# A change to a kernel

A Trainium2 kernel in raw Bass. Each change is traced through the code before it is run; then its result is given, and at the end why.

## The inputs

From the reference program:

~~~python
kernel_name = 'mk_xattn_ffn_d1_seqx_r4_1a51a3'
~~~

The reference program's inputs, by name, type and shape:

~~~text
x: float32 [4, 512, 512]
ctx_2048: float32 [4, 512, 512]
L0_xattn_Wh: float32 [4, 128, 128]
L0_xattn_wg_w: float32 [512, 512]
L0_xattn_wo_w: float32 [512, 512]
L0_xattn_gn_gamma: float32 [512]
L0_xattn_gn_beta: float32 [512]
L0_ffn_Wg: float32 [16, 512]
L0_ffn_W1: float32 [16, 352, 512]
L0_ffn_W3: float32 [16, 352, 512]
L0_ffn_W2: float32 [16, 512, 352]
L0_ffn_Ws1: float32 [704, 512]
L0_ffn_Ws3: float32 [704, 512]
L0_ffn_Ws2: float32 [512, 704]
~~~

## The kernel

This version passes the check below. Parts that the changes do not touch are left out, as marked.

~~~python
from contextlib import ExitStack
import concourse.bass as bass
from concourse import mybir
ALU = mybir.AluOpType
ACT = mybir.ActivationFunctionType
F32 = mybir.dt.float32
F32R = mybir.dt.float32r
BF16 = mybir.dt.bfloat16
I32 = mybir.dt.int32
U32 = mybir.dt.uint32
AX = mybir.AxisListType.X
P = 128
B, S, D = 4, 512, 512
H, HD = 4, 128
KT = D // P
ST = S // P
Q = 32
NQ = P // Q
TOK = B * S
NT = TOK // P
E, G, TOPG, TOPK = 16, 4, 2, 4
EG = E // G
INTER = 352
IC = 3
N_SHARED = 2
XR = 4
XG = 4
GR = 4
NW = E + N_SHARED
W13 = KT * 2 * INTER
WCOL = W13 + IC * D
NR = TOK * TOPK // P + E
NRP = NR + 4
PIECE = 2 * WCOL // NT
LN_EPS, GN_EPS = 1e-5, 1e-3
SENTINEL = -9.0
C_ID, C_UP, C_ONE = 0, 128, 256
C_IOTA, C_CAP, C_LT, C_LG, C_TILE, C_KDEC = 384, 400, 416, 672, 688, 768
C_EPS = 784
C_ALL = 786
HC_W, HC_WT = TOK, TOK + HD
HCOL = TOK + 2 * HD
AT_OFF = [0, 512, 896, 1152]
AT_COL = 1280
def pipeline(eng, tiles, parts, ramp=2, ring=2, each_pass=None):
    most = max(a for a, _ in parts)
    least = min(a for a, _ in parts)
    lo = min(max(0, ramp - least), tiles)
    hi = max(lo, tiles - max(0, most))
    hi -= (hi - lo) % ring
    def peeled(s):
        for ahead, fn in parts:
            t = s + ahead
            if 0 <= t < tiles:
                fn(t, t % ring, t // ring)
    for s in range(-max(0, most), lo):
        peeled(s)
    with eng.Fori(0, (hi - lo) // ring) as j:
        if each_pass:
            each_pass(j)
        for u in range(ring):
            for ahead, fn in parts:
                t = lo + u + ahead
                fn(ring * j + t, t % ring, j + t // ring)
    for s in range(hi, tiles - min(0, least)):
        peeled(s)
def xattn_moe(nc, x, heads, wg, wo, gn, wr, wexp, tables, qdecay, out):
    outer = ExitStack()
    with outer:
        def psum(name, shape, dt):
            return outer.enter_context(nc.psum_tensor(name, shape, dt))
        def sem(name):
            return outer.enter_context(nc.semaphore(name))
        def keep(name, shape, dt):
            return outer.enter_context(nc.sbuf_tensor(name, shape, dt))
# ... lines 76 to 79 left out
        x1 = res[:, :].rearrange("p (t n) -> p t n", t=NT)
        raw = keep("raw", [P, 2, WCOL], F32)
# ... lines 82 to 84 left out
        with ExitStack() as front:
            wg_hi = front.enter_context(nc.sbuf_tensor("wg_hi", [P, KT, D], F32R))
            wg_lo = front.enter_context(nc.sbuf_tensor("wg_lo", [P, KT, D], F32R))
        with ExitStack() as early:
            def sb1(name, shape, dt):
                return early.enter_context(nc.sbuf_tensor(name, shape, dt))
# ... lines 91 to 104 left out
        with ExitStack() as front:
            xn_hi = front.enter_context(nc.sbuf_tensor("xn_hi", [P, 2, KT, P], F32R))
            xn_lo = front.enter_context(nc.sbuf_tensor("xn_lo", [P, 2, KT, P], F32R))
        with ExitStack() as mid:
            def sb2(name, shape, dt):
                return mid.enter_context(nc.sbuf_tensor(name, shape, dt))
# ... lines 111 to 126 left out
        def sb3(name, shape, dt):
            return keep(name, shape, dt)
# ... lines 129 to 132 left out
        hx = sb3("hx", [P, IC * P], F32)
        hhi = sb3("hhi", [P, IC * P], F32R)
        hlo = sb3("hlo", [P, IC * P], F32R)
        ysb = sb3("ysb", [P, 2, D], F32)
        scat = sb3("scat", [P, XR, D], F32)
        gath = raw[:, :, :].rearrange("p a n -> p (a n)")[:, 0:GR * TOPK * D].rearrange("p (r k n) -> p r k n", r=GR, k=TOPK)
        osb = sb3("osb", [P, 2, D], F32)
        rmax = sb3("rmax", [P, 2, NT], F32)
        score = sb3("score", [P, NT, E], F32)
        gsc = sb3("gsc", [P, NT, G], F32)
        gcmp = sb3("gcmp", [P, 2, NT, G * G], F32)
        gkeep = sb3("gkeep", [P, NT, G], F32)
        masked = sb3("masked", [P, NT, E], F32)
        top8 = sb3("top8", [P, NT, 8], F32)
# ... lines 147 to 151 left out
        tcmp = sb3("tcmp", [P, E * E], F32)
        ntile = sb3("ntile", [P, 2, E], F32)
        slot = sb3("slot", [P, NT * E], F32)
        pick = sb3("pick", [P, NT, TOPK * E], F32)
        slotf = sb3("slotf", [P, NT * TOPK], F32)
        sloti = sb3("sloti", [P, NT * TOPK], I32)
        slotc = sb3("slotc", [P, XR, TOPK], I32)
        ecmp = sb3("ecmp", [1, NR, E], F32)
        tabf = sb3("tabf", [1, NRP + E], F32)
        order = sb3("order", [1, NRP + E], I32)
        packf = sb3("packf", [1, NR // XG], F32)
        packed = sb3("packed", [1, NR // XG], I32)
        ps = psum("ps", [P, 8, 512], F32)
        gate_d = nc.dram_tensor("gate_d", [TOK, D], F32, kind="Internal").ap()
        xn_d = nc.dram_tensor("xn_d", [TOK, D], F32, kind="Internal").ap()
        xslot_d = nc.dram_tensor("xslot_d", [NR * P, D], F32, kind="Internal").ap()
        yslot_d = nc.dram_tensor("yslot_d", [NR * P, D], F32, kind="Internal").ap()
# ... lines 169 to 186 left out
        o_normed, o_gamma, o_beta, gated = (sem(n) for n in ("o_normed", "o_gamma", "o_beta", "gated"))
        a_tr, a_xT, a_mm = (sem(n) for n in ("a_tr", "a_xT", "a_mm"))
        x1_ready, l_stats, l_aggr, l_std, l_rstd, xn_ready = (sem(n) for n in ("x1_ready", "l_stats", "l_aggr", "l_std", "l_rstd", "xn_ready"))
        b_tr, b_xT, r_mm, r_ready = (sem(n) for n in ("b_tr", "b_xT", "r_mm", "r_ready"))
        xn_stored = [sem(f"xn_stored{p}") for p in range(2)]
        rt, rt_exp, rt_sel, rt_mm, rt_slots, rt_done = (sem(n) for n in ("rt", "rt_exp", "rt_sel", "rt_mm", "rt_slots", "rt_done"))
        raw_loaded = [sem(f"raw_loaded{p}") for p in range(2)]
        first_hi, first_lo, w_hi = (sem(n) for n in ("first_hi", "first_lo", "w_hi"))
        w13_ready, w2_ready = sem("w13_ready"), sem("w2_ready")
# ... lines 196 to 199 left out
        silu, h_ready, h_tr, h_hi, h_lo, h_pad = (sem(n) for n in ("silu", "h_ready", "h_tr", "h_hi", "h_lo", "h_pad"))
        mm2 = sem("mm2")
        y_out = sem("y_out")
        y_stored = [sem(f"y_stored{p}") for p in range(2)]
        scat_loaded = [sem(f"scat_loaded{r}") for r in range(XR)]
        scattered = [sem(f"scattered{r}") for r in range(XR)]
        slotc_ready = sem("slotc_ready")
        gathered = [sem(f"gathered{r}") for r in range(GR)]
        comb = sem("comb")
        out_stored = [sem(f"out_stored{p}") for p in range(2)]
        block = outer.enter_context(nc.Block())
        def hold(eng, sem, value):
            if type(value) is not int:
                value = eng.snap(eng.to_reg(value))
            eng.wait_ge(c_loaded, 16)
            eng.wait_ge(sem, value)
        def rows(dram, t):
            return dram[bass.ds(t * P, P), :]
        @block.sync
        def _(sp):
            sp.dma_start(xq[:, 0, :], rows(x, 0)).then_inc(x_loaded[0], 16)
            sp.dma_start(const[:, :], tables).then_inc(c_loaded, 16)
            sp.dma_start(xq[:, 1, :], rows(x, 1)).then_inc(x_loaded[1], 16)
            sp.dma_start(wg_sb[:, :, :], wg.rearrange("(k p) n -> p k n", p=P)).then_inc(w1_loaded, 16)
            def load_x(t, r, turn):
                if type(t) is int and t < 2:
                    return
                sp.wait_ge(s1_tr, t + 1)
                sp.dma_start(xq[:, r, :], rows(x, t)).then_inc(x_loaded[r], 16)
            def store_gate(t, r, turn):
                p = r % 2
                sp.wait_ge(s1_gate, 2 + t + 1)
                sp.dma_start(rows(gate_d, t), gate_out[:, p, :]).then_inc(gate_stored[p], 16)
            pipeline(sp, NT, [(3, load_x), (-1, store_gate)], ring=XR)
            sp.dma_start(wo_sb[:, :, :], wo.rearrange("(k p) n -> p k n", p=P)).then_inc(w3_loaded, 16)
            sp.dma_start(gn_sb[:, :, :], gn[None, :, :].to_broadcast([P, 2, D])).then_inc(w3_loaded, 16)
            sp.dma_start(wr_sb[:, :, :], wr.rearrange("(k p) n -> p k n", p=P)).then_inc(w3_loaded, 16)
            sp.wait_ge(zero_ready, 1)
            for c in range(NR // 8):
                sp.dma_start(xslot_d[c * 8 * P:(c + 1) * 8 * P, :].rearrange("(p r) n -> p r n", p=P),
                             zero[:, None, :].to_broadcast([P, 8, D])).then_inc(zeroed, 16)
            for p in range(2):
                sp.wait_ge(gate_stored[p], 16 * (NT // 2))
            def load_gate(t, p, half):
                if type(t) is not int or t >= 2:
                    sp.wait_ge(a_tr, t - 1)
                sp.dma_start(gin[:, p, :], rows(gate_d, t)).then_inc(gate_loaded[p], 16)
            def load_x3(t, p, half):
                if type(t) is not int or t >= 2:
                    sp.wait_ge(x1_ready, t - 1)
                sp.dma_start(xin[:, p, :], rows(x, t)).then_inc(x3_loaded[p], 16)
            def store_xn(t, p, half):
                sp.wait_ge(xn_ready, t + 1)
                sp.dma_start(rows(xn_d, t), xr[:, p, :]).then_inc(xn_stored[p], 16)
            pipeline(sp, NT, [(2, load_gate), (-1, store_xn), (1, load_x3)])
            for p in range(2):
                sp.wait_ge(xn_stored[p], 16 * (NT // 2))
            sp.wait_ge(r_ready, NT)
            def load_tile(base, src):
                def fn(t, r, turn):
                    sp.wait_ge(x_tr, base + t + 1)
                    blocks = rows(src, t).rearrange("(c i) (q n) -> i q c n", i=Q, q=NQ)
                    for q in range(NQ):
                        sp.dma_start(xg[q * Q:(q + 1) * Q, r, :].rearrange("i (c n) -> i c n", c=NQ),
                                     blocks[:, q, :, :]).then_inc(xg_loaded[r], 16)
                return fn
            def store_y(t, r, turn):
                p = r % 2
                sp.wait_ge(y_out, 2 + NT + t + 1)
                sp.dma_start(rows(yslot_d, t), ysb[:, p, :]).then_inc(y_stored[p], 16)
            def store_out(t, r, turn):
                p = r % 2
                sp.wait_ge(y_out, 2 + NT + NR + t + 1)
                sp.dma_start(rows(out, t), osb[:, p, :]).then_inc(out_stored[p], 16)
            pipeline(sp, NT, [(XG, load_tile(0, xn_d))], ring=XG)
            for r in range(XR):
                sp.wait_ge(scattered[r], 16 * TOPK * (NT // XR))
            pipeline(sp, NR, [(XG, load_tile(NT, xslot_d)), (-1, store_y)], ring=XG)
            pipeline(sp, NT, [(XG, load_tile(NT + NR, xn_d)), (-1, store_out)], ring=XG)
            for p in range(2):
                sp.wait_ge(out_stored[p], 16 * (NT // 2))
        @block.gpsimd
        def _(pool):
            def load_head(h):
                if h >= 2:
                    pool.wait_ge(s_mm, ST * (h - 1))
                pool.dma_start(head_in[:, h % 2, :], heads[h, :, :]).then_inc(head_loaded[h % 2], 16)
# ... lines 287 to 289 left out
            for h in range(2):
                pool.wait_ge(s1_tr, XR + 1 + 4 * h)
                load_head(h)
            pool.dma_start(qdec[:, :, :], qdecay[None, :, :].to_broadcast([P, H, S])).then_inc(qdec_loaded, 16)
            pool.wait_ge(s1_tr, XR + NT)
            for p in range(2):
                pool.dma_start(raw[:, p, :], wexp[p, :, :]).then_inc(raw_loaded[p], 16)
            def diagonals(h, p, half):
                for j in range(ST):
                    pool.wait_ge(at_max, ST * h + j + 1)
                    blk = at_sb[:, AT_OFF[j]:AT_OFF[j] + P]
                    pool.affine_select(out=blk, in_=blk, compare_op=ALU.is_ge, fill=0.0, base=0,
                                       pattern=[[1, P]], channel_multiplier=-1).then_inc(at_ready, 1)
# ... lines 303 to 306 left out
            def split(o, p, half, before):
                up, down = slice(0, W13), slice(W13, WCOL)
                hold(pool, raw_loaded[p], 16 * (half + 1))
                hold(pool, mm1, 2 + before)
                pool.tensor_copy(whi[:, p, up], raw[:, p, up]).then_inc(w_hi, 1)
                hold(pool, w_hi, 2 * o - 3)
                pool.tensor_tensor(wlo[:, p, up], raw[:, p, up], whi[:, p, up].bitcast(F32), ALU.subtract).then_inc(w13_ready, 1)
                hold(pool, mm2, before)
                pool.tensor_copy(whi[:, p, down], raw[:, p, down]).then_inc(w_hi, 1)
                hold(pool, w_hi, 2 * o - 2)
                pool.tensor_tensor(wlo[:, p, down], raw[:, p, down], whi[:, p, down].bitcast(F32), ALU.subtract).then_inc(w2_ready, 1)
            def next_raw(o, p):
                hold(pool, w13_ready, o + 1)
                hold(pool, w2_ready, o + 1)
                pool.dma_start(raw[:, p, :], wexp[bass.ds(o + 2, 1), :, :].rearrange("a p n -> p (a n)")).then_inc(raw_loaded[p], 16)
            def affine(t, p, half):
                hold(pool, o_normed, t + 1)
                pool.tensor_tensor(o_sb[:, bass.ds(t, 1), :], o_sb[:, bass.ds(t, 1), :], gn_sb[:, 0:1, :], ALU.mult).then_inc(o_gamma, 1)
                hold(pool, o_gamma, t + 1)
                pool.tensor_tensor(o_sb[:, bass.ds(t, 1), :], o_sb[:, bass.ds(t, 1), :], gn_sb[:, 1:2, :], ALU.add).then_inc(o_beta, 1)
            pool.wait_ge(w3_loaded, 48)
            pipeline(pool, NT, [(0, affine)], ramp=0)
            for o in range(2):
                pool.wait_ge(first_lo, NT)
                pool.dma_start(raw[:, o, :], wexp[o + 2, :, :]).then_inc(raw_loaded[o], 16)
            pool.wait_ge(rt_slots, 1)
            pool.wait_ge(zeroed, 16 * (NR // 8))
            def load_scat(t, r, turn):
                if type(t) is not int or t >= XR:
                    hold(pool, scattered[r], 16 * TOPK * turn)
                pool.dma_start(scat[:, r, :], rows(xn_d, t)).then_inc(scat_loaded[r], 16)
                pool.tensor_copy(slotc[:, r, :], sloti[:, bass.ds(t * TOPK, TOPK)]).then_inc(slotc_ready, 1)
            def scatter(t, r, turn):
                hold(pool, scat_loaded[r], 16 * (turn + 1))
                hold(pool, slotc_ready, t + 1)
                for k in range(TOPK):
                    pool.indirect_dma_start(
                        out=xslot_d, out_offset=bass.IndirectOffsetOnAxis(ap=slotc[:, r, k:k + 1], axis=0),
                        in_=scat[:, r, :], in_offset=None).then_inc(scattered[r], 16)
            pipeline(pool, NT, [(2, load_scat), (0, scatter)], ramp=XR, ring=XR)
            pool.wait_ge(rt_done, 1)
            def tiles_through(o):
                return pool.value_load(order[0:1, bass.ds(o + NRP - 2, 1)], min_val=NT, max_val=NT + NR)
            def set_and_next(o, p, half):
                split(o + 2, p, half + 1, tiles_through(o + 2))
                next_raw(o + 2, p)
            pipeline(pool, NW - 4, [(0, set_and_next)], ramp=0)
            for o in range(NW - 2, NW):
                split(o, o % 2, o // 2, tiles_through(o))
            for p in range(2):
                pool.wait_ge(y_stored[p], 16 * (NR // 2))
            def gather(t, r, turn):
                if type(t) is not int or t >= GR:
                    hold(pool, comb, TOPK * (t - GR + 1))
                pool.tensor_copy(slotc[:, r, :], sloti[:, bass.ds(t * TOPK, TOPK)]).then_inc(slotc_ready, 1)
                hold(pool, slotc_ready, NT + t + 1)
                for k in range(TOPK):
                    pool.indirect_dma_start(
                        out=gath[:, r, k, :], out_offset=None, in_=yslot_d,
                        in_offset=bass.IndirectOffsetOnAxis(ap=slotc[:, r, k:k + 1], axis=0)).then_inc(gathered[r], 16)
            pipeline(pool, NT, [(0, gather)], ramp=GR, ring=GR)
        @block.scalar
        def _(act):
            act.sem_inc(s1_gate, 2)
            act.sem_inc(y_out, 2)
            act.wait_ge(zero_ready, 1)
            act.activation(sd3[:, 0, 0:1], zero[:, 0:1], ACT.Sqrt).then_inc(warm, 1)
            act.wait_ge(c_loaded, 16)
            def wg_split():
                act.wait_ge(w1_loaded, 16)
                for k in range(KT):
                    act.activation(wg_hi[:, k, :], wg_sb[:, k, :], ACT.Copy).then_inc(wg_high, 1)
            def std_1(t, p, half):
                act.wait_ge(s1_aggr, t + 1)
                act.activation(sd1[:, p, 0:1], mv1[:, p, 1:2], ACT.Sqrt, bias=const[:, C_EPS:C_EPS + 1]).then_inc(s1_std, 1)
            def evac_1(t, p, half):
                act.wait_ge(s1_tr, XR + t + 1)
                act.wait_ge(s1_mm, t + 1)
                act.activation(xn_hi[:, p, :, :], ps[:, p, :], ACT.Copy).then_inc(s1_xT, 1)
            def keep_1(t, p, half):
                act.wait_ge(s1_xlo, t + 1)
                act.activation(xnT[:, :, bass.ds(t * P, P)], ps[:, p, :].rearrange("p (k n) -> p k n", k=KT), ACT.Copy).then_inc(s1_xnT, 1)
            def relu_1(t, p, half):
                act.wait_ge(s1_mm, 2 + t + 1)
                if type(t) is not int or t >= 2:
                    act.wait_ge(gate_stored[p], 16 * half)
                act.activation(gate_out[:, p, :], ps[:, 2 + p, :], ACT.Relu).then_inc(s1_gate, 1)
            def wg_first(t, p, half):
                if type(t) is int and t == 1:
                    wg_split()
# ... lines 397 to 418 left out
            def first_high(t, p, half):
                act.activation(whi_all[:, bass.ds(t * PIECE, PIECE)], raw_all[:, bass.ds(t * PIECE, PIECE)], ACT.Copy).then_inc(first_hi, 1)
            def evac_a(t, p, half):
                act.wait_ge(a_tr, t + 1)
                if type(t) is not int or t >= 2:
                    act.wait_ge(a_mm, t - 1)
                act.activation(xT[:, p, :, :], ps[:, p, :], ACT.Copy).then_inc(a_xT, 1)
            def evac_b(t, p, half):
                act.wait_ge(b_tr, t + 1)
                if type(t) is not int or t >= 2:
                    act.wait_ge(r_mm, t - 1)
                act.activation(xT2[:, p, :, :], ps[:, 4 + p, :], ACT.Copy).then_inc(b_xT, 1)
            def std_3(t, p, half):
                act.wait_ge(l_aggr, t + 1)
                act.activation(sd1[:, p, 0:1], mv1[:, p, 1:2], ACT.Sqrt, bias=const[:, C_EPS:C_EPS + 1]).then_inc(l_std, 1)
# ... lines 434 to 436 left out
            def silu_g(base):
                def fn(t, p, half):
                    act.wait_ge(mm1, 2 + base + t + 1)
                    act.wait_ge(h_ready, base + t)
                    act.activation(sg[:, :], ps[:, 2, 0:INTER], ACT.Silu).then_inc(silu, 1)
                return fn
            def x_high(base):
                def fn(t, p, half):
                    act.wait_ge(x_tr, XG + base + t + 1)
                    act.wait_ge(mm1, base + t + 1)
                    act.activation(xhi[:, p, :], ps[:, p, :], ACT.Copy).then_inc(x_hi, 1)
                return fn
            def h_high(base):
                def fn(t, p, half):
                    act.wait_ge(h_tr, base + t + 1)
                    act.wait_ge(mm2, base + t)
                    act.activation(hhi[:, :], ps[:, 4, 0:IC * P], ACT.Copy).then_inc(h_hi, 1)
                return fn
            def y_evac(t, p, half):
                act.wait_ge(mm2, NT + t + 1)
                if type(t) is not int or t >= 2:
                    act.wait_ge(y_stored[p], 16 * half)
                act.activation(ysb[:, p, :], ps[:, 5 + p, :], ACT.Copy).then_inc(y_out, 1)
            pipeline(act, NT, [(1, x_high(0)), (0, silu_g(0)), (0, h_high(0))])
            pipeline(act, NR, [(1, x_high(NT)), (0, silu_g(NT)), (-1, y_evac), (0, h_high(NT))])
            pipeline(act, NT, [(1, x_high(NT + NR)), (0, silu_g(NT + NR)), (0, h_high(NT + NR))])
        @block.tensor
        def _(pe):
            pe.sem_inc(s1_tr, XR)
            pe.sem_inc(s1_mm, 2)
            pe.sem_inc(mm1, 2)
            pe.wait_ge(c_loaded, 16)
            def transposes(dst, src, n, done):
                for k in range(n):
                    mm = pe.transpose(dst[:, k * P:(k + 1) * P], src[:, k * P:(k + 1) * P], ident)
                mm.then_inc(done, 1)
            def tr_1(t, r, turn):
                p = r % 2
                pe.wait_ge(s1_xn, t + 1)
                if type(t) is not int or t >= 2:
                    pe.wait_ge(s1_xlo, t - 1)
                    pe.wait_ge(s1_xnT, t - 1)
                transposes(ps[:, p, :], xq[:, r, :], KT, s1_tr)
            def gate_1(t, r, turn):
                p = r % 2
                pe.wait_ge(s1_xlo, t + 1)
# ... lines 483 to 535 left out
            def tr_a(t, p, half):
                pe.wait_ge(gated, t + 1)
                if type(t) is not int or t >= 2:
                    pe.wait_ge(a_xT, t - 1)
                transposes(ps[:, p, :], gin[:, p, :], KT, a_tr)
            def proj(t, p, half):
                pe.wait_ge(a_xT, t + 1)
                if type(t) is not int or t >= 2:
                    pe.wait_ge(x1_ready, t - 1)
                for k in range(KT):
                    mm = pe.matmul(ps[:, 2 + p, :], xT[:, p, k, :], wo_sb[:, k, :], start=(k == 0), stop=(k == KT - 1))
                mm.then_inc(a_mm, 1)
            def tr_b(t, p, half):
                pe.wait_ge(xn_ready, t + 1)
                if type(t) is not int or t >= 2:
                    pe.wait_ge(b_xT, t - 1)
                transposes(ps[:, 4 + p, :], xr[:, p, :], KT, b_tr)
            def router(t, p, half):
                pe.wait_ge(b_xT, t + 1)
                if type(t) is not int or t >= 2:
                    pe.wait_ge(r_ready, t - 1)
                for k in range(KT):
                    mm = pe.matmul(ps[:, 6 + p, 0:E], xT2[:, p, k, :], wr_sb[:, k, :], start=(k == 0), stop=(k == KT - 1))
                mm.then_inc(r_mm, 1)
            pipeline(pe, NT, [(1, tr_a), (0, proj), (-1, tr_b), (-2, router)])
            def route(t, r, turn):
                if type(t) is not int or t != 1:
                    return
                pe.wait_ge(rt_sel, 1)
                pe.wait_ge(cbf_ready, 1)
                pe.matmul(ps[:, 7, 0:NT * E], cbf[:, 0, :], sel[:, :], start=True, stop=False, skip_group_check=True)
                for d in range(1, NT):
                    pe.matmul(ps[:, 7, d * E:NT * E], cbf[:, 1, :], sel[:, 0:(NT - d) * E], start=False, stop=(d == NT - 1), skip_group_check=True)
                for i in range(NT):
                    mm = pe.matmul(ps[:, 7, NT * E:(NT + 1) * E], cbf[:, 1, :], sel[:, i * E:(i + 1) * E], start=(i == 0), stop=(i == NT - 1))
                mm.then_inc(rt_mm, 1)
            def up(base, which):
                def fn(t, r, turn):
                    p = r % 2
                    a, need = which(t, 2 + r)
                    pe.wait_ge(x_lo, base + t + 1)
                    pe.wait_ge(h_ready, base + t)
                    pe.wait_ge(w13_ready, need)
                    for m in range(2):
                        for k in range(KT):
                            c = (2 * k + m) * INTER
                            xh, xl = xhi[:, p, k * P:(k + 1) * P], xlo[:, p, k * P:(k + 1) * P]
                            wh, wl = whi[:, a, c:c + INTER], wlo[:, a, c:c + INTER]
                            pe.matmul(ps[:, 2 + m, 0:INTER], xh, wh, start=(k == 0), stop=False)
                            pe.matmul(ps[:, 2 + m, 0:INTER], xh, wl, start=False, stop=False)
                            mm = pe.matmul(ps[:, 2 + m, 0:INTER], xl, wh, start=False, stop=(k == KT - 1))
                    mm.then_inc(mm1, 1)
                return fn
            def down(base, which):
                def fn(t, r, turn):
                    p = r % 2
                    a, need = which(t, (r + 2) % XG)
                    pe.wait_ge(h_lo, base + t + 1)
                    pe.wait_ge(w2_ready, need)
                    pe.wait_ge(y_out, base + t + 1)
                    for k in range(IC):
                        c = W13 + k * D
                        hh, hl = hhi[:, k * P:(k + 1) * P], hlo[:, k * P:(k + 1) * P]
                        wh, wl = whi[:, a, c:c + D], wlo[:, a, c:c + D]
                        pe.matmul(ps[:, 5 + p, :], hh, wh, start=(k == 0), stop=False)
                        pe.matmul(ps[:, 5 + p, :], hh, wl, start=False, stop=False)
                        mm = pe.matmul(ps[:, 5 + p, :], hl, wh, start=False, stop=(k == IC - 1))
                    mm.then_inc(mm2, 1)
                return fn
            def tr_h(base):
                def fn(t, p, half):
                    pe.wait_ge(h_ready, base + t + 1)
                    pe.wait_ge(h_lo, base + t)
                    transposes(ps[:, 4, :], hx[:, :], IC, h_tr)
                return fn
            words = []
            def load_words(j):
                words[:] = [pe.value_load(packed[0:1, bass.ds(j + i, 1)], min_val=0, max_val=32 ** XG - 1) for i in range(2)]
            def routed(t, entry):
                if type(t) is int:
                    need = pe.value_load(order[0:1, t:t + 1], min_val=2, max_val=E + 1)
                else:
                    need = words[entry // XG] // 32 ** (entry % XG) % 32
                return bass.ds((need + 1) % 2, 1), need
            def phase(base, tiles, which, each_pass=None):
                extra = [(0, route)] if base == 0 else []
                pipeline(pe, tiles, extra + [(-1, down(base, which)), (0, tr_h(base)), (1, up(base, which))],
                         ring=XG, each_pass=each_pass)
            pe.wait_ge(h_pad, 1)
            pe.wait_ge(r_ready, NT)
            phase(0, NT, lambda t, place: (0, 1))
            pe.wait_ge(rt_done, 1)
            phase(NT, NR, routed, load_words)
            phase(NT + NR, NT, lambda t, place: (1, NW))
        @block.vector
        def _(dve):
            def norm_1(t, r, turn):
                p = r % 2
                hold(dve, x_loaded[r], 16 * (turn + 1))
                dve.bn_stats(st1[:, p, :], xq[:, r, :]).then_inc(s1_stats, 1)
                hold(dve, s1_stats, t + 1)
                dve.bn_aggr(mv1[:, p, :], st1[:, p, :]).then_inc(s1_aggr, 1)
                dve.wait_ge(s1_std, t + 1)
                dve.reciprocal(sd1[:, p, 1:2], sd1[:, p, 0:1]).then_inc(s1_rstd, 1)
                dve.wait_ge(s1_rstd, t + 1)
                dve.tensor_scalar(xq[:, r, :], xq[:, r, :], mv1[:, p, 0:1], sd1[:, p, 1:2], ALU.subtract, ALU.mult).then_inc(s1_xn, 1)
            def low_1(t, r, turn):
                p = r % 2
                dve.wait_ge(s1_xT, t + 1)
                if type(t) is not int or t >= 2:
                    dve.wait_ge(s1_mm, t + 1)
                dve.tensor_tensor(xn_lo[:, p, :, :], ps[:, p, :].rearrange("p (k n) -> p k n", k=KT),
                                  xn_hi[:, p, :, :].bitcast(F32), ALU.subtract).then_inc(s1_xlo, 1)
            def wg_rest(t, r, turn):
                if type(t) is int and t == 1:
                    for k in range(KT):
                        dve.wait_ge(wg_high, k + 1)
                        dve.tensor_tensor(wg_lo[:, k, :], wg_sb[:, k, :], wg_hi[:, k, :].bitcast(F32), ALU.subtract).then_inc(wg_low, 1)
# ... lines 654 to 695 left out
            def first_low(t, p, half):
                dve.wait_ge(first_hi, t + 1)
                at = bass.ds(t * PIECE, PIECE)
                dve.tensor_tensor(wlo_all[:, at], raw_all[:, at], whi_all[:, at].bitcast(F32), ALU.subtract).then_inc(first_lo, 1)
            def norm_o(t, p, half):
                dve.tensor_scalar(o_sb[:, bass.ds(t, 1), :], o_sb[:, bass.ds(t, 1), :], mv3[:, bass.ds(t, 1), 0],
                                  sd3[:, 1, bass.ds(t, 1)], ALU.subtract, ALU.mult).then_inc(o_normed, 1)
            def gate_o(t, p, half):
                dve.wait_ge(o_beta, t + 1)
                dve.wait_ge(gate_loaded[p], 16 * (half + 1))
                dve.tensor_tensor(gin[:, p:p + 1, :], gin[:, p:p + 1, :], o_sb[:, bass.ds(t, 1), :], ALU.mult).then_inc(gated, 1)
# ... lines 707 to 722 left out
            def keep_logits(t, p, half):
                dve.wait_ge(r_mm, t + 1)
                dve.tensor_copy(logits[:, bass.ds(t, 1), :], ps[:, 6 + p:7 + p, 0:E]).then_inc(r_ready, 1)
# ... lines 726 to 730 left out
            def step(ins):
                steps[0] += 1
                ins.then_inc(rt, 1)
                dve.wait_ge(rt, steps[0])
# ... lines 735 to 740 left out
            def h_mult(base):
                def fn(t, p, half):
                    dve.wait_ge(silu, base + t + 1)
                    dve.wait_ge(h_tr, base + t)
                    dve.tensor_tensor(hx[:, 0:INTER], ps[:, 3, 0:INTER], sg[:, :], ALU.mult).then_inc(h_ready, 1)
                return fn
            def x_turn(base):
                def fn(t, r, turn):
                    p = r % 2
                    dve.wait_ge(xg_loaded[r], 16 * NQ * (base // XG + turn + 1))
                    if base or type(t) is not int or t >= 2:
                        dve.wait_ge(x_lo, base + t - 1)
                    dve.transpose(ps[:, p, :], xg[:, r, :].rearrange("p (c k j) -> p k c j", c=NQ, k=KT)).then_inc(x_tr, 1)
                return fn
            def x_low(base):
                def fn(t, r, turn):
                    p = r % 2
                    dve.wait_ge(x_hi, base + t + 1)
                    dve.tensor_tensor(xlo[:, p, :], ps[:, p, :], xhi[:, p, :].bitcast(F32), ALU.subtract).then_inc(x_lo, 1)
                return fn
            def h_low(base):
                def fn(t, p, half):
                    dve.wait_ge(h_hi, base + t + 1)
                    dve.tensor_tensor(hlo[:, :], ps[:, 4, 0:IC * P], hhi[:, :].bitcast(F32), ALU.subtract).then_inc(h_lo, 1)
                return fn
            def add_shared(base):
              def fn(t, r, turn):
                p = r % 2
                dve.wait_ge(mm2, base + t + 1)
                dve.tensor_tensor(x1[:, bass.ds(t, 1), :], x1[:, bass.ds(t, 1), :], ps[:, 5 + p:6 + p, :], ALU.add).then_inc(y_out, 1)
              return fn
# ... lines 772 to 777 left out
            def r_scores():
                dve.wait_ge(rt_exp, 1)
                step(dve.tensor_reduce(rmax[:, 0, :], score[:, :, :], AX, ALU.add))
                step(dve.reciprocal(rmax[:, 1, :], rmax[:, 0, :]))
                step(dve.tensor_tensor(score[:, :, :], score[:, :, :], rmax[:, 1, :, None].to_broadcast([P, NT, E]), ALU.mult))
                step(dve.tensor_reduce(gsc[:, :, :], score[:, :, :].rearrange("p t (g e) -> p (t g) e", g=G), AX, ALU.max))
                step(dve.tensor_tensor(beats.rearrange("p t (g o) -> p t g o", g=G), other, mine, ALU.is_gt))
                step(dve.tensor_tensor(ties.rearrange("p t (g o) -> p t g o", g=G), other, mine, ALU.is_equal))
            def r_groups():
                step(dve.tensor_tensor(ties, ties, const[:, None, C_LG:C_LG + G * G].to_broadcast([P, NT, G * G]), ALU.mult))
                step(dve.tensor_tensor(beats, beats, ties, ALU.add))
                step(dve.tensor_reduce(gkeep[:, :, :], beats.rearrange("p t (g o) -> p (t g) o", g=G), AX, ALU.add))
                step(dve.tensor_scalar(gkeep[:, :, :], gkeep[:, :, :], TOPG - 0.5, -2.0, ALU.is_gt, ALU.mult))
                step(dve.tensor_tensor(masked[:, :, :].rearrange("p t (g e) -> p (t g) e", g=G),
                                       score[:, :, :].rearrange("p t (g e) -> p (t g) e", g=G),
                                       gkeep[:, :, :].rearrange("p t g -> p (t g)")[:, :, None].to_broadcast([P, NT * G, EG]), ALU.add))
                for t in range(NT):
                    last = dve.max(top8[:, t, :], masked[:, t, :])
                step(last)
            def r_experts():
                for t in range(NT):
                    last = dve.max_index(top8i[:, t, :], top8[:, t, :], masked[:, t, :])
                step(last)
                step(dve.tensor_copy(top8f[:, :, :], top8i[:, :, :]))
                step(dve.tensor_tensor(hot, top8f[:, :, 0:TOPK, None].to_broadcast([P, NT, TOPK, E]),
                                       const[:, None, None, C_IOTA:C_IOTA + E].to_broadcast([P, NT, TOPK, E]), ALU.is_equal))
                step(dve.tensor_reduce(self32[:, :, :], onehot[:, :, :].rearrange("p t (k e) -> p t e k", k=TOPK), AX, ALU.add))
                dve.tensor_copy(sel[:, :], self32[:, :, :].rearrange("p t e -> p (t e)")).then_inc(rt_sel, 1)
            def r_places():
# ... lines 807 to 814 left out
                step(dve.scalar_tensor_tensor(slot[:, :].rearrange("p (t e) -> p t e", t=NT), ntile[:, 1, None, :].to_broadcast([P, NT, E]),
                                              float(P), ps[:, 7, 0:NT * E].rearrange("p (t e) -> p t e", t=NT), ALU.mult, ALU.add))
            def r_slots():
                step(dve.tensor_tensor(pick[:, :, :].rearrange("p t (k e) -> p t k e", k=TOPK), hot,
                                       slot[:, :].rearrange("p (t e) -> p t e", t=NT)[:, :, None, :].to_broadcast([P, NT, TOPK, E]), ALU.mult))
                step(dve.tensor_reduce(slotf[:, :], pick[:, :, :].rearrange("p t (k e) -> p (t k) e", k=TOPK), AX, ALU.add))
                dve.tensor_copy(sloti[:, :], slotf[:, :]).then_inc(rt_slots, 1)
            def r_tables():
                step(dve.tensor_tensor(ntile[0:1, 0, :], ntile[0:1, 0, :], ntile[0:1, 1, :], ALU.add))
                step(dve.tensor_tensor(ecmp[:, :, :], ntile[0:1, 0, None, :].to_broadcast([1, NR, E]),
# ... lines 825 to 831 left out
                entry = [tabf[:, i:i + XG * (n - 1) + 1:XG] for i in range(2, 2 + XG)]
                step(dve.scalar_tensor_tensor(packf[:, :], entry[3], 32.0, entry[2], ALU.mult, ALU.add))
                step(dve.scalar_tensor_tensor(packf[:, :], packf[:, :], 32.0, entry[1], ALU.mult, ALU.add))
                step(dve.scalar_tensor_tensor(packf[:, :], packf[:, :], 32.0, entry[0], ALU.mult, ALU.add))
                dve.tensor_copy(packed[:, :], packf[:, :]).then_inc(rt_done, 1)
            def route(t, r, turn):
                if type(t) is int and t < 3:
                    for part in ((r_experts,), (r_places, r_slots), (r_tables,))[t]:
                        part()
            def combine(t, r, turn):
                dve.wait_ge(gathered[r], 16 * TOPK * (turn + 1))
                for k in range(TOPK):
                    if k:
                        dve.wait_ge(comb, TOPK * t + k)
                    dve.scalar_tensor_tensor(x1[:, bass.ds(t, 1), :], gath[:, r, k:k + 1, :], top8[:, bass.ds(t, 1), k],
                                             x1[:, bass.ds(t, 1), :], ALU.mult, ALU.add).then_inc(comb, 1)
            def finish(t, r, turn):
                p = r % 2
                dve.wait_ge(mm2, NT + NR + t + 1)
                dve.wait_ge(comb, TOPK * (t + 1))
                if type(t) is not int or t >= 2:
                    dve.wait_ge(out_stored[p], 16 * (GR // 2 * turn + r // 2))
                dve.tensor_tensor(osb[:, p:p + 1, :], x1[:, bass.ds(t, 1), :], ps[:, 5 + p:6 + p, :], ALU.add).then_inc(y_out, 1)
            r_scores()
            r_groups()
            pipeline(dve, NT, [(2, x_turn(0)), (1, x_low(0)), (0, h_mult(0)), (-1, add_shared(0)), (0, h_low(0)), (0, route)], ring=XG)
            pipeline(dve, NR, [(2, x_turn(NT)), (1, x_low(NT)), (0, h_mult(NT)), (0, h_low(NT))], ring=XG)
            pipeline(dve, NT, [(2, x_turn(NT + NR)), (1, x_low(NT + NR)), (0, h_mult(NT + NR)), (0, h_low(NT + NR)), (-1, combine), (-1, finish)], ring=GR)
def constants():
    import numpy as np
    c = np.zeros((P, C_ALL), np.float32)
    r = np.arange(P)
    c[:, C_ID:C_ID + P] = np.eye(P)
    c[:, C_UP:C_UP + P] = r[:, None] < r[None, :]
    c[:, C_ONE:C_ONE + P] = 1.0
    e = np.arange(E)
    c[:, C_IOTA:C_IOTA + E] = e
    c[:, C_CAP:C_CAP + E] = P * e
    c[:, C_LT:C_LT + E * E] = (e[None, :] < e[:, None]).reshape(-1)
    g = np.arange(G)
    c[:, C_LG:C_LG + G * G] = (g[None, :] < g[:, None]).reshape(-1)
    c[:, C_TILE:C_TILE + NR] = np.arange(NR)
    c[:, C_EPS] = LN_EPS
    c[:, C_EPS + 1] = GN_EPS
    gam = 1.0 - 2.0 ** (-5.0 - np.arange(H, dtype=np.float64))
    query = gam[:, None] ** -np.arange(S, dtype=np.float64)[None, :]
    key = 1.0 / query / np.sqrt(np.cumsum(query, axis=1)) / np.sqrt(float(HD))
    c[:, C_KDEC:C_KDEC + H * ST] = key.reshape(H * ST, P).T
    return c, query.astype(np.float32)
def kernel(**inputs):
# ... lines 882 to 889 left out
    def pieces(w1, w3, w2):
        def blocked(w):
            return w.T.reshape(NQ, KT, Q, INTER).transpose(1, 0, 2, 3).reshape(KT, P, INTER)
        up = np.stack([blocked(w1), blocked(w3)], axis=2)
        down = np.zeros((IC * P, D), w2.dtype)
        down[:INTER] = w2.T
        return np.concatenate([up.transpose(1, 0, 2, 3).reshape(P, W13),
                               down.reshape(IC, P, D).transpose(1, 0, 2).reshape(P, IC * D)], axis=1)
# ... lines 898 to 908 left out
    aps = [nc.dram_tensor(n, a.shape, mybir.dt.from_np(a.dtype), kind="ExternalInput").ap() for n, a in arrays.items()]
    out = nc.dram_tensor("y_out", (B, S, D), F32, kind="ExternalOutput").ap()
# ... lines 911 to 914 left out
~~~

## The check

Each version is built for the chip and then run in the instruction-level simulator with its race detector on. The run must end, and the outputs must be finite and agree with the reference within bounds. A version can fail by a data race, a semaphore race, a deadlock, NaN or inf, wrong values, a read of memory that it has not written, or a refusal by the build. The simulator fills memory that was never written with NaN and refuses most reads of bytes that still belong to an earlier tile.

## Change 1, to the kernel above

~~~diff
--- before.py
+++ after.py
@@ -34,6 +34,7 @@
 PIECE = 2 * WCOL // NT
 LN_EPS, GN_EPS = 1e-5, 1e-3
 SENTINEL = -9.0
+LAG, PACE, SOON = 3, 5, 10
 C_ID, C_UP, C_ONE = 0, 128, 256
 C_IOTA, C_CAP, C_LT, C_LG, C_TILE, C_KDEC = 384, 400, 416, 672, 688, 768
 C_EPS = 784
@@ -64,6 +65,36 @@
                 fn(ring * j + t, t % ring, j + t // ring)
     for s in range(hi, tiles - min(0, least)):
         peeled(s)
+def stream(eng, phases, aheads, ring, ramp=2):
+    most, least = max(aheads), min(aheads)
+    starts = [sum(ph[0] for ph in phases[:i]) for i in range(len(phases) + 1)]
+    def peeled(s):
+        for i, ahead in enumerate(aheads):
+            for p, (tiles, looped, fns, each_pass) in enumerate(phases):
+                t = s + ahead - starts[p]
+                if 0 <= t < tiles and fns[i]:
+                    fns[i](t, t % ring, t // ring)
+    at = -max(0, most)
+    for p, (tiles, looped, fns, each_pass) in enumerate(phases):
+        lo = starts[p] + min(max(0, ramp - least), tiles)
+        hi = max(lo, starts[p] + tiles - max(0, most))
+        hi = hi - (hi - lo) % ring if looped else lo
+        while at < lo:
+            peeled(at)
+            at += 1
+        if hi > lo:
+            with eng.Fori(0, (hi - lo) // ring) as j:
+                if each_pass:
+                    each_pass(j)
+                for u in range(ring):
+                    for i, ahead in enumerate(aheads):
+                        t = lo - starts[p] + u + ahead
+                        if fns[i]:
+                            fns[i](ring * j + t, t % ring, j + t // ring)
+            at = hi
+    while at < starts[-1] - min(0, least):
+        peeled(at)
+        at += 1
 def xattn_moe(nc, x, heads, wg, wo, gn, wr, wexp, tables, qdecay, out):
     outer = ExitStack()
     with outer:
@@ -136,7 +167,6 @@
         ysb = sb3("ysb", [P, 2, D], F32)
         scat = sb3("scat", [P, XR, D], F32)
         gath = raw[:, :, :].rearrange("p a n -> p (a n)")[:, 0:GR * TOPK * D].rearrange("p (r k n) -> p r k n", r=GR, k=TOPK)
-        osb = sb3("osb", [P, 2, D], F32)
         rmax = sb3("rmax", [P, 2, NT], F32)
         score = sb3("score", [P, NT, E], F32)
         gsc = sb3("gsc", [P, NT, G], F32)
@@ -155,7 +185,6 @@
         pick = sb3("pick", [P, NT, TOPK * E], F32)
         slotf = sb3("slotf", [P, NT * TOPK], F32)
         sloti = sb3("sloti", [P, NT * TOPK], I32)
-        slotc = sb3("slotc", [P, XR, TOPK], I32)
         ecmp = sb3("ecmp", [1, NR, E], F32)
         tabf = sb3("tabf", [1, NRP + E], F32)
         order = sb3("order", [1, NRP + E], I32)
@@ -203,7 +232,6 @@
         y_stored = [sem(f"y_stored{p}") for p in range(2)]
         scat_loaded = [sem(f"scat_loaded{r}") for r in range(XR)]
         scattered = [sem(f"scattered{r}") for r in range(XR)]
-        slotc_ready = sem("slotc_ready")
         gathered = [sem(f"gathered{r}") for r in range(GR)]
         comb = sem("comb")
         out_stored = [sem(f"out_stored{p}") for p in range(2)]
@@ -251,10 +279,6 @@
             def store_xn(t, p, half):
                 sp.wait_ge(xn_ready, t + 1)
                 sp.dma_start(rows(xn_d, t), xr[:, p, :]).then_inc(xn_stored[p], 16)
-            pipeline(sp, NT, [(2, load_gate), (-1, store_xn), (1, load_x3)])
-            for p in range(2):
-                sp.wait_ge(xn_stored[p], 16 * (NT // 2))
-            sp.wait_ge(r_ready, NT)
             def load_tile(base, src):
                 def fn(t, r, turn):
                     sp.wait_ge(x_tr, base + t + 1)
@@ -263,19 +287,36 @@
                         sp.dma_start(xg[q * Q:(q + 1) * Q, r, :].rearrange("i (c n) -> i c n", c=NQ),
                                      blocks[:, q, :, :]).then_inc(xg_loaded[r], 16)
                 return fn
+            def first_tiles(t, p, half):
+                if type(t) is int and t == NT - 2:
+                    sp.wait_ge(gated, XG)
+                    for r in range(XG):
+                        sp.wait_ge(xn_stored[r % 2], 16 * (r // 2 + 1))
+                        load_tile(0, xn_d)(r, r, 0)
+            pipeline(sp, NT, [(2, load_gate), (-1, store_xn), (1, load_x3), (0, first_tiles)])
+            for p in range(2):
+                sp.wait_ge(xn_stored[p], 16 * (NT // 2))
+            sp.wait_ge(r_ready, NT)
+            def next_tile(t, r, turn):
+                if type(t) is not int or t >= XG:
+                    load_tile(0, xn_d)(t, r, turn)
             def store_y(t, r, turn):
                 p = r % 2
                 sp.wait_ge(y_out, 2 + NT + t + 1)
                 sp.dma_start(rows(yslot_d, t), ysb[:, p, :]).then_inc(y_stored[p], 16)
             def store_out(t, r, turn):
-                p = r % 2
                 sp.wait_ge(y_out, 2 + NT + NR + t + 1)
-                sp.dma_start(rows(out, t), osb[:, p, :]).then_inc(out_stored[p], 16)
-            pipeline(sp, NT, [(XG, load_tile(0, xn_d))], ring=XG)
+                sp.wait_ge(comb, TOPK * (t + 1))
+                sp.dma_start(rows(out, t), x1[:, t, :]).then_inc(out_stored[r % 2], 16)
+            def load_scat(t, r, turn):
+                if type(t) is not int or t >= XR:
+                    sp.wait_ge(scattered[r], 16 * TOPK * turn)
+                sp.dma_start(scat[:, r, :], rows(xn_d, t)).then_inc(scat_loaded[r], 16)
+            pipeline(sp, NT, [(XG, next_tile), (-2, load_scat)], ring=XG)
             for r in range(XR):
                 sp.wait_ge(scattered[r], 16 * TOPK * (NT // XR))
-            pipeline(sp, NR, [(XG, load_tile(NT, xslot_d)), (-1, store_y)], ring=XG)
-            pipeline(sp, NT, [(XG, load_tile(NT + NR, xn_d)), (-1, store_out)], ring=XG)
+            stream(sp, [(NR, True, (load_tile(NT, xslot_d), store_y, None), None),
+                        (NT, False, (load_tile(NT + NR, xn_d), None, store_out), None)], (XG, -1, -3), XG)
             for p in range(2):
                 sp.wait_ge(out_stored[p], 16 * (NT // 2))
         @block.gpsimd
@@ -331,19 +372,12 @@
                 pool.dma_start(raw[:, o, :], wexp[o + 2, :, :]).then_inc(raw_loaded[o], 16)
             pool.wait_ge(rt_slots, 1)
             pool.wait_ge(zeroed, 16 * (NR // 8))
-            def load_scat(t, r, turn):
-                if type(t) is not int or t >= XR:
-                    hold(pool, scattered[r], 16 * TOPK * turn)
-                pool.dma_start(scat[:, r, :], rows(xn_d, t)).then_inc(scat_loaded[r], 16)
-                pool.tensor_copy(slotc[:, r, :], sloti[:, bass.ds(t * TOPK, TOPK)]).then_inc(slotc_ready, 1)
-            def scatter(t, r, turn):
-                hold(pool, scat_loaded[r], 16 * (turn + 1))
-                hold(pool, slotc_ready, t + 1)
+            for t in range(NT):
+                pool.wait_ge(scat_loaded[t % XR], 16 * (t // XR + 1))
                 for k in range(TOPK):
                     pool.indirect_dma_start(
-                        out=xslot_d, out_offset=bass.IndirectOffsetOnAxis(ap=slotc[:, r, k:k + 1], axis=0),
-                        in_=scat[:, r, :], in_offset=None).then_inc(scattered[r], 16)
-            pipeline(pool, NT, [(2, load_scat), (0, scatter)], ramp=XR, ring=XR)
+                        out=xslot_d, out_offset=bass.IndirectOffsetOnAxis(ap=sloti[:, t * TOPK + k:t * TOPK + k + 1], axis=0),
+                        in_=scat[:, t % XR, :], in_offset=None).then_inc(scattered[t % XR], 16)
             pool.wait_ge(rt_done, 1)
             def tiles_through(o):
                 return pool.value_load(order[0:1, bass.ds(o + NRP - 2, 1)], min_val=NT, max_val=NT + NR)
@@ -355,16 +389,13 @@
                 split(o, o % 2, o // 2, tiles_through(o))
             for p in range(2):
                 pool.wait_ge(y_stored[p], 16 * (NR // 2))
-            def gather(t, r, turn):
-                if type(t) is not int or t >= GR:
-                    hold(pool, comb, TOPK * (t - GR + 1))
-                pool.tensor_copy(slotc[:, r, :], sloti[:, bass.ds(t * TOPK, TOPK)]).then_inc(slotc_ready, 1)
-                hold(pool, slotc_ready, NT + t + 1)
+            for t in range(NT):
+                if t >= GR:
+                    pool.wait_ge(comb, TOPK * (t - GR + 1))
                 for k in range(TOPK):
                     pool.indirect_dma_start(
-                        out=gath[:, r, k, :], out_offset=None, in_=yslot_d,
-                        in_offset=bass.IndirectOffsetOnAxis(ap=slotc[:, r, k:k + 1], axis=0)).then_inc(gathered[r], 16)
-            pipeline(pool, NT, [(0, gather)], ramp=GR, ring=GR)
+                        out=gath[:, t % GR, k, :], out_offset=None, in_=yslot_d,
+                        in_offset=bass.IndirectOffsetOnAxis(ap=sloti[:, t * TOPK + k:t * TOPK + k + 1], axis=0)).then_inc(gathered[t % GR], 16)
         @block.scalar
         def _(act):
             act.sem_inc(s1_gate, 2)
@@ -458,8 +489,8 @@
                     act.wait_ge(y_stored[p], 16 * half)
                 act.activation(ysb[:, p, :], ps[:, 5 + p, :], ACT.Copy).then_inc(y_out, 1)
             pipeline(act, NT, [(1, x_high(0)), (0, silu_g(0)), (0, h_high(0))])
-            pipeline(act, NR, [(1, x_high(NT)), (0, silu_g(NT)), (-1, y_evac), (0, h_high(NT))])
-            pipeline(act, NT, [(1, x_high(NT + NR)), (0, silu_g(NT + NR)), (0, h_high(NT + NR))])
+            stream(act, [(NR, True, (x_high(NT), silu_g(NT), y_evac, h_high(NT)), None),
+                         (NT, True, (x_high(NT + NR), silu_g(NT + NR), None, h_high(NT + NR)), None)], (1, 0, -1, 0), 2)
         @block.tensor
         def _(pe):
             pe.sem_inc(s1_tr, XR)
@@ -617,16 +648,12 @@
                 else:
                     need = words[entry // XG] // 32 ** (entry % XG) % 32
                 return bass.ds((need + 1) % 2, 1), need
-            def phase(base, tiles, which, each_pass=None):
-                extra = [(0, route)] if base == 0 else []
-                pipeline(pe, tiles, extra + [(-1, down(base, which)), (0, tr_h(base)), (1, up(base, which))],
-                         ring=XG, each_pass=each_pass)
             pe.wait_ge(h_pad, 1)
-            pe.wait_ge(r_ready, NT)
-            phase(0, NT, lambda t, place: (0, 1))
+            first, last = (lambda t, place: (0, 1)), (lambda t, place: (1, NW))
+            pipeline(pe, NT, [(0, route), (-1, down(0, first)), (0, tr_h(0)), (1, up(0, first))], ring=XG)
             pe.wait_ge(rt_done, 1)
-            phase(NT, NR, routed, load_words)
-            phase(NT + NR, NT, lambda t, place: (1, NW))
+            stream(pe, [(NR, True, (down(NT, routed), tr_h(NT), up(NT, routed)), load_words),
+                        (NT, True, (down(NT + NR, last), tr_h(NT + NR), up(NT + NR, last)), None)], (-1, 0, 1), XG)
         @block.vector
         def _(dve):
             def norm_1(t, r, turn):
@@ -835,28 +862,35 @@
                 step(dve.scalar_tensor_tensor(packf[:, :], packf[:, :], 32.0, entry[0], ALU.mult, ALU.add))
                 dve.tensor_copy(packed[:, :], packf[:, :]).then_inc(rt_done, 1)
             def route(t, r, turn):
-                if type(t) is int and t < 3:
-                    for part in ((r_experts,), (r_places, r_slots), (r_tables,))[t]:
+                if type(t) is int and t < 4:
+                    for part in ((r_scores, r_groups), (r_experts,), (r_places, r_slots), (r_tables,))[t]:
                         part()
-            def combine(t, r, turn):
-                dve.wait_ge(gathered[r], 16 * TOPK * (turn + 1))
-                for k in range(TOPK):
-                    if k:
-                        dve.wait_ge(comb, TOPK * t + k)
-                    dve.scalar_tensor_tensor(x1[:, bass.ds(t, 1), :], gath[:, r, k:k + 1, :], top8[:, bass.ds(t, 1), k],
-                                             x1[:, bass.ds(t, 1), :], ALU.mult, ALU.add).then_inc(comb, 1)
-            def finish(t, r, turn):
+            def add_last(t, r, turn):
                 p = r % 2
                 dve.wait_ge(mm2, NT + NR + t + 1)
-                dve.wait_ge(comb, TOPK * (t + 1))
-                if type(t) is not int or t >= 2:
-                    dve.wait_ge(out_stored[p], 16 * (GR // 2 * turn + r // 2))
-                dve.tensor_tensor(osb[:, p:p + 1, :], x1[:, bass.ds(t, 1), :], ps[:, 5 + p:6 + p, :], ALU.add).then_inc(y_out, 1)
-            r_scores()
-            r_groups()
-            pipeline(dve, NT, [(2, x_turn(0)), (1, x_low(0)), (0, h_mult(0)), (-1, add_shared(0)), (0, h_low(0)), (0, route)], ring=XG)
-            pipeline(dve, NR, [(2, x_turn(NT)), (1, x_low(NT)), (0, h_mult(NT)), (0, h_low(NT))], ring=XG)
-            pipeline(dve, NT, [(2, x_turn(NT + NR)), (1, x_low(NT + NR)), (0, h_mult(NT + NR)), (0, h_low(NT + NR)), (-1, combine), (-1, finish)], ring=GR)
+                if t < SOON:
+                    dve.wait_ge(comb, TOPK * max(0, t - 2))
+                else:
+                    dve.wait_ge(comb, TOPK * (t + 1))
+                dve.tensor_tensor(x1[:, t:t + 1, :], x1[:, t:t + 1, :], ps[:, 5 + p:6 + p, :], ALU.add).then_inc(y_out, 1)
+            def combine(quarter):
+                def fn(s, r, turn):
+                    begin, end = (max(0, min(TOPK * NT, ((4 * u + v) - 4 * LAG) * PACE // 4)) for u, v in ((s, quarter), (s, quarter + 1)))
+                    for n in range(begin, end):
+                        t, k = n // TOPK, n % TOPK
+                        if k == 0:
+                            dve.wait_ge(gathered[t % GR], 16 * TOPK * (t // GR + 1))
+                            if t < SOON:
+                                dve.wait_ge(y_out, 2 + NT + NR + t + 1)
+                        if n:
+                            dve.wait_ge(comb, n)
+                        dve.scalar_tensor_tensor(x1[:, t:t + 1, :], gath[:, t % GR, k:k + 1, :], top8[:, t:t + 1, k],
+                                                 x1[:, t:t + 1, :], ALU.mult, ALU.add).then_inc(comb, 1)
+                return fn
+            pipeline(dve, NT, [(2, x_turn(0)), (1, x_low(0)), (0, h_mult(0)), (-1, add_shared(0)), (0, h_low(0)), (1, route)], ring=XG)
+            stream(dve, [(NR, True, (x_turn(NT), None, x_low(NT), None, h_mult(NT), None, None, h_low(NT), None), None),
+                         (NT, False, (x_turn(NT + NR), combine(0), x_low(NT + NR), combine(1), h_mult(NT + NR), add_last, combine(2),
+                                      h_low(NT + NR), combine(3)), None)], (2, 0, 1, 0, 0, -1, 0, 0, 0), XG)
 def constants():
     import numpy as np
     c = np.zeros((P, C_ALL), np.float32)
~~~

### Trace

1. The hunks, in order.
 - New constants LAG, PACE, SOON = 3, 5, 10, and a `stream` helper that runs two phases without a gap.
 - `osb`, `slotc` and `slotc_ready` go. Later `sb3` buffers move down.
 - SP: `first_tiles` loads xg inside the xn pipeline. `load_scat` moves to SP. `store_out` reads `x1` directly. The last two phases go through `stream`.
 - Pool: scatter and gather are unrolled and take offsets from `sloti`. `gath` still aliases `raw`.
 - ACT and PE: the last two phases are streamed. PE loses `wait_ge(r_ready, NT)`.
 - DVE: `r_scores`/`r_groups` move into `route` with ahead 1. `finish` becomes `add_last` (x1, banks 5/6, y_out, comb). `combine` is cut into four quarters per step.

2. SP `first_tiles`. Aheads 2, -1, 1, 0 give lo = 3 and hi = 14, cut to 13, so s = 14 is peeled and `t == NT - 2` is an int. Could `xn_stored[0] >= 16` be met by mixed stores? Store 2 needs `xn_ready` 3, and tile 2 reuses slot 0 of `xr`. The wait that protects that slot belongs to norm_x1, which is left out, so this is not settled. At s = 14 all the input loads are already issued, since `load_x3(15)` comes before `first_tiles`. Blocking there starves nobody.

3. PE without the `r_ready` wait. `up(0)` waits `x_lo >= 1`. DVE produces that after `keep_logits(15)`, so the old readers of banks 2, 3 and 6 are done. Banks 4 and 5 follow `b_xT`, which the router waited for. This is ordered.

4. DVE `route` with ahead 1: route(0) runs at s = -1, (1) at 0, (2) at 1 and (3) at 2. lo = 3, so all are peeled. PE's route(1) at s = 1 needs `rt_sel`, which DVE gives at s = 0. The pairing is the old one.

5. `load_scat` on SP: lo = 4, so the loop starts at t = 2 with turn 0, a wait for 0 that passes. Tile 4 waits `scattered[0] >= 64`, the four scatters of tile 0. These need `rt_slots` from DVE s = 1, whose xg tiles 0 to 3 are already loaded. No cycle. `scat_loaded[r]` has one load in flight.

6. `stream` bounds.
 - PE phase 0: lo 3, hi 79, the same word alignment as before. Up t = 4, r = 0 reads entry 2, and down t = 2 reads entry 0. Phase 1: lo 83, hi 95.
 - ACT: 3..79, then 83..95.
 - SP: 5..73, then peeled to 98.
 - DVE: 3..75, then peeled to s = 96.
 Slot numbers survive because 80 is a multiple of 4. The function tuples on DVE have nine entries, matching nine aheads.

7. `y_out` is now raised by ACT (`y_evac`) and DVE (`add_last`) close together. Can `add_last(0)` come before `y_evac(79)`? ACT at s = 80 issues `y_evac(79)` and then `h_high` for item 96. `down` of item 96 waits `h_lo >= 97`, which follows that `h_hi`. The Trainium skill calls ScalarE a strict FIFO, so `y_evac(79)` comes first. After it, y_out = 2 + 16 + 80 = 98.

8. PE `up` of item 96 now precedes `down(79)` and waits `w13_ready >= 18`. Split 17 needs split 16 finished, hence mm2 up to tiles_through(16). There are at most 64 + 15 = 79 real tiles, so the value is at most 95. `down(78)` has brought mm2 to 95. No cycle.

9. Gather into `raw`. The last op of `split(17)` reads `raw[:, 1, down]`, flat 7168 to 8703. `gath` r = 3, k = 2..3 covers 7168 to 8191. Formerly the `slotc` copy and its hold stood between them. Now only `y_stored` does, and PE waits for w2_ready 18 only at `down` of item 96, after `down(79)`. Does anything order that Pool read before the Pool DMA? Only issue order remains. The skill says that consecutive Pool instructions are no barrier between Q7 cores, and `next_raw` waits for `w2_ready` in the same situation. A possible race stays open, though in time many tiles are likely to lie between.

10. DVE last phase, local step u. Order inside a step: x_turn(u+2), combine(0), x_low, combine(1), h_mult, `add_last(u-1)`, combine(2), h_low, combine(3). Quarter w = 4u + v runs n from (w-12)*5//4 to (w-11)*5//4.
 - u = 3, v = 0: n = 0, tile 0, needs y_out >= 99. `add_last(0)` ran at u = 1. Fine.
 - Tile 8, n = 32: (26*5)//4 = 32 and (27*5)//4 = 33, so w = 38, u = 9, v = 2. `add_last(8)` stands earlier in step 9. Fine.
 - Tile 9, n = 36: (29*5)//4 = 36 and (30*5)//4 = 37, so w = 41, u = 10, v = 1. With `t < SOON` it waits `y_out >= 2 + NT + NR + t + 1` = 108.

11. Who brings y_out to 108? After steps 1 to 9, `add_last(0..8)` has run: 98 + 9 = 107. The 108th increment is `add_last(9)`, at position 5 of step 10, behind combine(1) at position 3 on the same in-order queue. No other engine increments y_out at this stage. DVE waits for its own later instruction.

12. Cross-check on the other side of SOON. `add_last(10)` at u = 11 waits `comb >= 44`. Quarters through v = 1 end at (46-12)*5//4 = 42. That wait is also unreachable, so the interleave does not fit SOON = 10. The earlier `comb` waits are met: `add_last(9)` needs 28, and 36 are issued.

13. Ranking. The hang at local step 10 depends on no data and no timing. SP `store_out(9)` and the remaining DVE work then wait for ever. The gather-over-`raw` race comes earlier in the run but depends on how same-queue Pool order is counted. The certain fault is expected to decide: the run should stop in deadlock, with a data race as the second possibility.

Verdict before the run: it deadlocks (chance of passing: 3 in 100).

### Result

The version failed with a data race.

~~~text
RaceCondition: Single-core race (core 0)
WRITE(raw) without proper synchronization with prior op READ(raw) which is Pool instruction #214, but this WRITE is only synchronized with Pool instructions through #213. The current op is SDMA packets on SWDGE queue 0 (qPoolDynamic) engines 0,1,2,3,4,5,6,7,8,9,10,11,12,13,14,15 (#101 on engine 0).
Prior Instruction I-1392 :  PL TensorTensor wait:S[w_hi]>=32 out=[dt.float32r@wlo_set+7168:[[8704, 128], [1, 1536]]] in=[dt.float32@raw_set+7168:[[8704, 128], [1, 1536]], dt.float32@whi_set+7168:[[8704, 128], [1, 1536]]] op=AluOpType.subtract  update:S[w2_ready]++1
Current Instruction I-1439 :  PL DMACopy out=[dt.float32@raw_set+7168:[[8704, 128], [1, 512]]] in=[dt.float32@yslot_d_set:[[512, 10240], [1, 512]], dt.int32@sloti_set+14:[[64, 128], [1, 1]], R[Pool_last_index_1437]] queue=qPoolDynamic mode=Copy oob_is_err=True cce_op=AluOpType.bypass single_packet=False ant_dge_precooked=False  update:S[gathered3]+=16
~~~

## Trying a fix

Step 9 found it: I-1392, Pool #214, is `split(17)`'s closing read of `raw`; I-1439 gathers tile 3, k = 2 over it, ordered only through #213. Pool needs `w2_ready >= NW` before gathering. Steps 11 and 12 name waits that would block next, mended here too.

~~~diff
--- before.py
+++ after.py
@@ -35,5 +35,5 @@
 LN_EPS, GN_EPS = 1e-5, 1e-3
 SENTINEL = -9.0
-LAG, PACE, SOON = 3, 5, 10
+LAG, PACE = 3, 5
 C_ID, C_UP, C_ONE = 0, 128, 256
 C_IOTA, C_CAP, C_LT, C_LG, C_TILE, C_KDEC = 384, 400, 416, 672, 688, 768
@@ -390,4 +390,5 @@
             for p in range(2):
                 pool.wait_ge(y_stored[p], 16 * (NR // 2))
+            pool.wait_ge(w2_ready, NW)
             for t in range(NT):
                 if t >= GR:
@@ -869,8 +870,6 @@
                 p = r % 2
                 dve.wait_ge(mm2, NT + NR + t + 1)
-                if t < SOON:
-                    dve.wait_ge(comb, TOPK * max(0, t - 2))
-                else:
-                    dve.wait_ge(comb, TOPK * (t + 1))
+                issued = (4 * (t + 1) + 2 - 4 * LAG) * PACE // 4
+                dve.wait_ge(comb, max(0, min(TOPK * (t + 1), issued)))
                 dve.tensor_tensor(x1[:, t:t + 1, :], x1[:, t:t + 1, :], ps[:, 5 + p:6 + p, :], ALU.add).then_inc(y_out, 1)
             def combine(quarter):
@@ -881,6 +880,6 @@
                         if k == 0:
                             dve.wait_ge(gathered[t % GR], 16 * TOPK * (t // GR + 1))
-                            if t < SOON:
-                                dve.wait_ge(y_out, 2 + NT + NR + t + 1)
+                        if t < (s if quarter >= 2 else s - 1):
+                            dve.wait_ge(y_out, 2 + NT + NR + t + 1)
                         if n:
                             dve.wait_ge(comb, n)
~~~

`split(17)` raises `w2_ready` to 18, so every Pool read of `raw` precedes the gathers. Before `add_last(t)`, 5t - 8 combines are issued: tiles 9 to 11 straddle it. The new waits count only earlier instructions on DVE, while `store_out` still waits for both counts. All 64 combines fit by local step 15, since 52 * 5 // 4 = 65. The risk is an unseen race in the streamed tail, or one resting on lines left out. Chance of passing: 82 in 100.

The patched version passed the check.

The run confirms that the patched version builds, ends and matches the reference in the simulator; it was not run on a chip. The patch cures the race, and nothing named in the change is given up except the `SOON` split. `w2_ready` could instead be waited for just before the gather of t = 3, k = 2, leaving the earlier gathers free. The waits on `comb` and `y_out` were not tested alone. The new waits on `y_out` do not count DVE's instructions alone: their count also includes ACT's `y_evac` increments, which step 7 places before `add_last(0)`. That `w2_ready` stands at 2 before `split(2)`, so that `split(17)` brings it to 18, rests on lines left out; the printed waits in `next_raw` and the pass agree with it.

## Why change 1 failed

The deciding rule, from the message and the Trainium skill alike, is that issue order on Pool is not completion. In the kernel before the change the `slotc` copy ran on Pool after the subtract, and `hold(pool, slotc_ready, NT + t + 1)` waited for it. Each core reaches that copy only after its share of the subtract.

The second fault falls under another rule: an in-order queue must not wait for an increment that only a later instruction of the same queue can give. Where `add_last` falls inside a tile's combines, each side may wait only for what was issued before it.

If the subtract ran late, it could read gathered rows and spoil `wlo`. Whether this happens on a chip was not run.

The trace in hindsight. Step 13 went wrong, in ranking. Step 9 had found the exact pair and the missing wait, yet left it as "a possible race stays open", leaning on "in time many tiles are likely to lie between". Elapsed time orders nothing, and the Pool rule it had just cited decides the point.

The printed code also fixes which fault is met first. Gathers for t < `GR` wait for no `comb`, so t = 3 is issued without waiting for any `combine`. The hang at tile 9 needs `combine` to have passed tiles 0 to 8, each behind its `gathered` wait. The racing gather therefore precedes the hang on every schedule. Step 13 said that the race comes earlier and still put the hang first.

The counts behind the hang in steps 10 to 12 hold. One side figure in step 12 is off: 37 combines, not 36, stand before `add_last(9)`, since (42 - 12) * 5 // 4 = 37, and its wait for 28 is covered either way. That hang is a second fault, masked in the first run and never seen in a run of its own. The patched version mends both, so its pass does not show the hang separately.

To carry over. When a change removes a Pool copy and the wait on it from in front of a Pool DMA that overwrites a buffer, check that some remaining wait covers the last Pool compute read of those bytes. If none does, and no explicit drain stands between, count it as a race and see whether it is reached before any later hang.
